# A change to a kernel

A Trainium2 kernel in Tile for eight cores. Each change is traced through the code before it is run; then its result is given, and at the end why.

## The inputs

From the reference program:

~~~python
kernel_name = 'mk_sandwich_d1_jaxref_r8_ff4196'
~~~

The reference program's inputs, by name, type and shape, before any split over the cores:

~~~text
L0_attn_x: bfloat16 [16, 512, 128]
L0_attn_Wq: bfloat16 [128, 128]
L0_attn_Wk: bfloat16 [128, 128]
L0_attn_Wv: bfloat16 [128, 128]
L0_attn_Wo: bfloat16 [128, 128]
L0_attn_W_down_kv: bfloat16 [128, 32]
L0_attn_W_up_k: bfloat16 [32, 128]
L0_attn_W_up_v: bfloat16 [32, 128]
L0_ffn_wq: bfloat16 [128, 128]
L0_ffn_wk: bfloat16 [128, 128]
L0_ffn_wv: bfloat16 [128, 128]
L0_ffn_wo: bfloat16 [128, 128]
L0_ffn_w_router: bfloat16 [128, 8]
L0_ffn_wg: bfloat16 [8, 128, 384]
L0_ffn_wu: bfloat16 [8, 128, 384]
L0_ffn_wd: bfloat16 [8, 384, 128]
L0_ffn_g1: bfloat16 [128]
L0_ffn_g2: bfloat16 [128]
~~~

## The kernel

This version passes the check below.

~~~python
import numpy as np
from concourse import mybir
F32 = mybir.dt.float32
BF16 = mybir.dt.bfloat16
F16 = mybir.dt.float16
ALU = mybir.AluOpType
ACTF = mybir.ActivationFunctionType
AX = mybir.AxisListType
P = "L0_attn_"
Q = "L0_ffn_"
def input_shard_spec():
    return {"L0_attn_x": (("core_a", "core_b", "hbm"), None, None)}
def _tables():
    k = np.arange(128)[:, None]
    q = np.arange(128)[None, :]
    cfix = np.minimum(1.0, np.exp(-2e-4 * (k - q)))
    p = np.arange(128)
    mask = ((p[:, None] % 32) // 8 == np.arange(4)[None, :]).astype(np.float64)
    ones = (p % 32 == 8).astype(np.float64)[:, None]
    first = np.concatenate([cfix, mask, ones], axis=1).astype(np.float32)
    inv = 1.0 / 10000.0 ** (np.arange(0, 8, 2, dtype=np.float32) / 8)
    ang = np.arange(512, dtype=np.float32)[None, :] * inv[p % 4][:, None]
    rope = np.concatenate([np.cos(ang), np.sin(ang)], axis=1).astype(np.float32)
    sel = np.zeros((128, 4, 128), np.float16)
    pat = np.zeros((128, 4, 128), np.float16)
    for i in range(4):
        for j in range(4):
            for d in range(8):
                sel[32 * i + 8 * j + d, j, 32 * i + d] = 1.0
                pat[32 * i + 8 * j + d, j, 32 * i + 8] = -0.35
    half = np.concatenate([np.eye(128, dtype=np.float16), sel.reshape(128, 512), pat.reshape(128, 512)], axis=1)
    return np.ascontiguousarray(first), np.ascontiguousarray(rope), np.ascontiguousarray(half)
def kernel(tc, ins, outs):
    nc = tc.nc
    V, G, A, T = nc.vector, nc.gpsimd, nc.scalar, nc.tensor
    out = outs[0]
    first_np, rope_np, half_np = _tables()
    d_first = nc.inline_tensor(first_np, name="tab_first")
    d_rope = nc.inline_tensor(rope_np, name="tab_rope")
    d_half = nc.inline_tensor(half_np, name="tab_half")
    from contextlib import ExitStack
    with ExitStack() as es:
        cp = es.enter_context(tc.sbuf_pool(name="const", bufs=1))
        wp = es.enter_context(tc.sbuf_pool(name="work", bufs=2))
        pp = es.enter_context(tc.psum_pool(name="psum", bufs=1))
        def ct(shape, dt, name):
            return cp.tile(shape, dt, name=name, tag=name)
        def wt(shape, dt, tag, bufs=2):
            return wp.tile(shape, dt, name=tag, tag=tag, bufs=bufs)
        PSB = {"sc": 2, "dg": 2, "pv": 1, "mm": 1}
        def ps(tag, shape, dt=F32):
            return pp.tile(shape, dt, name=tag, tag=tag, bufs=PSB[tag])
        nhalf = ct([128, 8], F32, "nhalf")
        G.memset(nhalf[:], -0.5)
        warm = ct([128, 1], F32, "warm")
        G.tensor_tensor(warm[:], nhalf[:, 0:1], nhalf[:, 0:1], ALU.mult)
        G.tensor_tensor(warm[:], warm[:], nhalf[:, 0:1], ALU.pow)
        tq = ct([128, 512], F32, "tq")
        G.iota(tq[:], pattern=[[1, 512]], base=-256, channel_multiplier=0, allow_small_or_imprecise_dtypes=True)
        E_ = ct([128, 1024], F32, "etab")
        Ep, Em = E_[:, 0:512], E_[:, 512:1024]
        A.activation(Ep, tq[:], ACTF.Exp, scale=1e-4)
        A.activation(Em, tq[:], ACTF.Exp, scale=-1e-4)
        xt = ct([128, 8, 128], BF16, "xt")
        xin = ins[P + "x"]
        def load_x(eng, b, h):
            eng.dma_start(
                out=xt[:, 4 * b + 2 * h : 4 * b + 2 * h + 2, :],
                in_=xin[b, 256 * h : 256 * h + 256, :].rearrange("(c p) d -> p c d", p=128),
            )
        tabi = ct([128, 128], F16, "tabi")
        ident = tabi[:]
        tab32 = ct([128, 133], F32, "tab32")
        tab16 = ct([128, 1024], F16, "tab16")
        wk = ct([128, 128], BF16, "wk")
        wv = ct([128, 128], BF16, "wv")
        wdn = ct([128, 32], BF16, "wdn")
        wq = ct([128, 128], BF16, "wq")
        wuk = ct([32, 128], BF16, "wuk")
        wuv = ct([32, 128], BF16, "wuv")
        load_x(nc.sync, 0, 0)
        load_x(nc.scalar, 0, 1)
        nc.sync.dma_start(out=wk[:], in_=ins[P + "Wk"][:, :])
        nc.scalar.dma_start(out=wv[:], in_=ins[P + "Wv"][:, :])
        nc.gpsimd.dma_start(out=tabi[:], in_=d_half[:, 0:128])
        nc.sync.dma_start(out=wdn[:], in_=ins[P + "W_down_kv"][:, :])
        nc.scalar.dma_start(out=wuk[:], in_=ins[P + "W_up_k"][:, :])
        nc.sync.dma_start(out=wq[:], in_=ins[P + "Wq"][:, :])
        nc.scalar.dma_start(out=tab32[:], in_=d_first[:, :])
        nc.sync.dma_start(out=wuv[:], in_=ins[P + "W_up_v"][:, :])
        cfix = tab32[:, 0:128]
        kmask = tab32[:, 128:132]
        onesr = tab32[:, 132:133]
        load_x(nc.sync, 1, 0)
        load_x(nc.sync, 1, 1)
        w2 = {}
        for n in ("wq", "wk", "wv"):
            w2[n] = ct([128, 128], BF16, "w2" + n)
            nc.sync.dma_start(out=w2[n][:], in_=ins[Q + n][:, :])
        wo1 = ct([128, 128], BF16, "wo1")
        wo2 = ct([128, 128], BF16, "wo2")
        for t, n in ((wo1, P + "Wo"), (wo2, Q + "wo")):
            src = ins[n][:, :].rearrange("(i j d) n -> j i d n", i=4, j=4)
            for j in range(4):
                nc.sync.dma_start(out=t[32 * j : 32 * j + 32, :], in_=src[j])
        rope = ct([128, 1024], F32, "rope")
        nc.sync.dma_start(out=rope[:], in_=d_rope[:, :])
        cosT, sinT = rope[:, 0:512], rope[:, 512:1024]
        nc.sync.dma_start(out=tab16[:], in_=d_half[:, 128:1152])
        gg = ct([128, 2], BF16, "gg")
        nc.sync.dma_start(out=gg[:, 0:1], in_=ins[Q + "g1"][:].rearrange("(p o) -> p o", o=1))
        nc.sync.dma_start(out=gg[:, 1:2], in_=ins[Q + "g2"][:].rearrange("(p o) -> p o", o=1))
        wr = ct([128, 8], BF16, "wr")
        nc.sync.dma_start(out=wr[:], in_=ins[Q + "w_router"][:, :])
        wg = ct([128, 8, 384], BF16, "wg")
        wu = ct([128, 8, 384], BF16, "wu")
        wd = ct([128, 8, 3, 128], BF16, "wd")
        nc.sync.dma_start(out=wg[:], in_=ins[Q + "wg"][:, :, :].rearrange("x d h -> d x h"))
        nc.sync.dma_start(out=wu[:], in_=ins[Q + "wu"][:, :, :].rearrange("x d h -> d x h"))
        for hc in range(3):
            nc.sync.dma_start(
                out=wd[:, :, hc, :], in_=ins[Q + "wd"][:, 128 * hc : 128 * hc + 128, :].rearrange("x p d -> p x d")
            )
        wuvp = ct([32, 4, 4, 8], BF16, "wuvp")
        wvp = ct([128, 4, 4, 8], BF16, "wvp")
        rot = {}
        gf = ct([128, 2], F32, "gf")
        acomp = ct([128, 32], F16, "acomp")
        v1s = {}
        for b in range(2):
            v1s[b] = ct([128, 4, 16, 9], F16, "v1%d" % b)
            G.memset(v1s[b][:, :, :, 8:9], 1.0)
        def prep_first():
            wkv = ct([128, 128], F16, "wkv")
            wkvT = ct([128, 128], F16, "wkvT")
            V.tensor_tensor(wkv[:], wk[:], wv[:], ALU.add)
            pt = ps("mm", [128, 512], F16)
            T.transpose(pt[:, 0:128], wkv[:], ident)
            A.copy(wkvT[:], pt[:, 0:128])
            pm = ps("dg", [128, 512], F32)
            T.matmul(pm[:, 0:32], wkvT[:], wdn[:], start=True, stop=True)
            A.copy(acomp[:], pm[:, 0:32])
            G.tensor_copy(out=wuvp[:], in_=wuv[:].rearrange("p (i j d) -> p j i d", i=4, j=4))
        def prep_second():
            G.tensor_copy(out=wvp[:], in_=w2["wv"][:].rearrange("p (i j d) -> p j i d", i=4, j=4))
            for n in ("wq", "wk"):
                rot[n] = ct([128, 16, 8], BF16, "rot" + n)
                src = w2[n][:].rearrange("p (h e) -> p h e", e=8)
                G.tensor_scalar(rot[n][:, :, 0:4], src[:, :, 4:8], -1.0, None, ALU.mult)
                G.tensor_copy(out=rot[n][:, :, 4:8], in_=src[:, :, 0:4])
            G.tensor_copy(out=gf[:], in_=gg[:])
        recall = ct([128, 2, 2, 64], F32, "recall")
        def ln_stats(mv, srcs, tag):
            for c, s in enumerate(srcs):
                st = wt([128, 6], F32, "st", 4)
                V.bn_stats(st[:], s)
                V.bn_aggr(mv[:, c, :], st[:])
        def power(dst, src, n):
            G.tensor_tensor(dst, src, nhalf[:, 0:n], ALU.pow)
        x1 = ct([128, 8, 128], F32, "x1")
        yv = ct([128, 8, 128], F32, "yv")
        hv = ct([128, 8, 128], F32, "hv")
        res = ct([128, 8, 128], BF16, "res")
        SC1 = 1.0 / (float(np.sqrt(np.float32(128.0))) + 1e-8)
        SC2 = float(8 ** -0.5)
        def transpose_to(dst, src, n, scale=None, tag="mm", act=False):
            pt = ps(tag, [128, 512], F16)
            for c in range(n):
                T.transpose(pt[:, 128 * c : 128 * c + 128], src[:, c, :], ident)
            if act:
                A.activation(dst, pt[:, 0 : 128 * n], ACTF.Copy, scale=1.0 if scale is None else scale)
            elif scale is None:
                V.tensor_copy(out=dst, in_=pt[:, 0 : 128 * n])
            else:
                V.tensor_scalar(dst, pt[:, 0 : 128 * n], scale, None, ALU.mult)
        ynTs = {}
        L1 = {}
        def pre1(b):
            first = b == 0
            xb = xt[:, 4 * b : 4 * b + 4, :]
            mv = wt([128, 4, 2], F32, "mv")
            ln_stats(mv, [xb[:, c, :] for c in range(4)], "a")
            ve = wt([128, 4], F32, "ve")
            V.tensor_scalar(ve[:], mv[:, :, 1], 1e-5, None, ALU.add)
            r = wt([128, 4], F32, "r")
            power(r[:], ve[:], 4)
            xn = wt([128, 4, 128], F16, "xn")
            for c in range(4):
                eng = V if first else G
                eng.tensor_scalar(xn[:, c, :], xb[:, c, :], mv[:, c, 0:1], r[:, c : c + 1], ALU.subtract, ALU.mult)
            if first:
                prep_first()
            xnT = wt([128, 512], F16, "xnT")
            transpose_to(xnT[:], xn, 4, tag="mm")
            pl = ps("sc" if first else "mm", [128, 512], F32)
            T.matmul(pl[0:32, :], acomp[:], xnT[:], start=True, stop=True)
            latT = wt([32, 512], F16, "latT")
            if first:
                A.copy(latT[:], pl[0:32, :])
            else:
                V.tensor_copy(out=latT[:], in_=pl[0:32, :])
            qq = [wt([128, 512], F16, "qs0"), wt([128, 512], F16, "qs1")]
            kms = [wt([128, 4, 512], F16, "km0"), wt([128, 4, 512], F16, "km1")]
            pq = ps("sc" if first else "mm", [128, 512], F32)
            T.matmul(pq[:], wq[:], xnT[:], start=True, stop=True)
            V.tensor_tensor(qq[0][:], pq[:], Em, ALU.mult)
            pk = ps("dg" if first else "mm", [128, 512], F32)
            T.matmul(pk[:], wuk[:], latT[:], start=True, stop=True)
            kc0 = wt([128, 512], F16, "kc0")
            V.tensor_tensor(kc0[:], pk[:], Ep, ALU.mult)
            kc1 = wt([128, 512], F16, "kc1")
            meng = V if first else G
            meng.tensor_scalar(kms[0][:, 0, :], kc0[:], kmask[:, 0:1], None, ALU.mult)
            V.tensor_tensor(kc1[:], pk[:], Em, ALU.mult)
            meng.tensor_scalar(kms[1][:, 0, :], kc1[:], kmask[:, 0:1], None, ALU.mult)
            V.tensor_tensor(qq[1][:], pq[:], Ep, ALU.mult)
            pv_ = ps("mm", [128, 512], F32)
            for c in range(4):
                T.matmul(pv_[:, 128 * c : 128 * c + 128], latT[:, 128 * c : 128 * c + 128], wuvp[:].rearrange("p a b c -> p (a b c)"), start=True, stop=True)
            v1 = v1s[b]
            V.tensor_copy(out=v1[:].rearrange("p c s e -> p (c s) e")[:, :, 0:8], in_=pv_[:].rearrange("p (a e) -> p a e", e=8))
            for j in range(1, 4):
                for s, kc in ((0, kc0), (1, kc1)):
                    G.tensor_scalar(kms[s][:, j, :], kc[:], kmask[:, j : j + 1], None, ALU.mult)
            o1 = wt([128, 4, 128], F16, "o")
            L1[b] = dict(kk=kms, qq=qq, v1=v1, o1=o1)
        OFF = [[(0, 128, 384), (1, 0, 128)], [(1, 256, 256), (2, 0, 256)], [(2, 384, 128), (3, 0, 384)]]
        def attn1(b, j):
            d = L1[b]
            kk, qq, v1, o1 = d["kk"], d["qq"], d["v1"], d["o1"]
            hh, jj = j // 2, j % 2
            if jj == 0:
                d["pv"] = ps("pv", [128, 4, 8, 9], F32)
                d["n"] = 0
            pv = d["pv"]
            def pvmm(src, qc, c, i):
                T.matmul(pv[:, qc, jj * 4 + i, :], src, v1[:, c, j * 4 + i, :], start=(d["n"] == 0), stop=(d["n"] >= 96), skip_group_check=True)
                d["n"] += 1
            dgs = wt([128, 4, 512], F32, "dgs", 2)
            for i in range(4):
                rows = slice(32 * i, 32 * i + 32)
                dg = ps("dg", [128, 512], F32)
                for c in range(4):
                    cs = slice(128 * c, 128 * c + 128)
                    T.matmul(dg[:, cs], kk[0][rows, j, cs], qq[0][rows, cs], start=True, stop=True)
                V.tensor_tensor(
                    dgs[:, i, :].rearrange("p (c q) -> p c q", q=128), dg[:].rearrange("p (c q) -> p c q", q=128),
                    cfix.unsqueeze(1).to_broadcast([128, 4, 128]), ALU.mult,
                )
            for bk in range(3):
                for ip in range(2):
                    sc = ps("sc", [128, 2, 512], F32)
                    for u in range(2):
                        i = 2 * ip + u
                        rows = slice(32 * i, 32 * i + 32)
                        off = 0
                        for c, qs, w in OFF[bk]:
                            s = 0 if qs > 128 * c else 1
                            T.matmul(sc[:, u, off : off + w], kk[s][rows, j, 128 * c : 128 * c + 128], qq[s][rows, qs : qs + w], start=True, stop=True)
                            off += w
                    pr = wt([128, 2, 512], BF16, "pr", 4)
                    A.activation(pr[:], sc[:], ACTF.Exp, scale=SC1)
                    for u in range(2):
                        off = 0
                        for c, qs, w in OFF[bk]:
                            for k in range(w // 128):
                                pvmm(pr[:, u, off : off + 128], qs // 128 + k, c, 2 * ip + u)
                                off += 128
            prd = wt([128, 4, 512], BF16, "prd", 2)
            A.activation(prd[:], dgs[:], ACTF.Exp, scale=SC1)
            for i in range(4):
                for c in range(4):
                    pvmm(prd[:, i, 128 * c : 128 * c + 128], c, c, i)
            if jj == 1:
                rc = recall[:, 0, b, 32 * hh : 32 * hh + 32].rearrange("p (q s) -> p q s", q=4)
                V.reciprocal(rc, pv[:, :, :, 8])
                V.tensor_tensor(
                    o1[:].rearrange("p c (h s e) -> p c h s e", h=2, e=8)[:, :, hh],
                    pv[:, :, :, 0:8], rc.unsqueeze(3).to_broadcast([128, 4, 8, 8]), ALU.mult,
                )
        def post1(b):
            xb = xt[:, 4 * b : 4 * b + 4, :]
            o1 = L1[b]["o1"]
            oT = wt([128, 512], F16, "oT")
            transpose_to(oT[:], o1, 4)
            pa = ps("mm", [128, 512], F32)
            for c in range(4):
                T.matmul(pa[:, 128 * c : 128 * c + 128], oT[:, 128 * c : 128 * c + 128], wo1[:], start=True, stop=True)
            mv = wt([128, 4, 2], F32, "mv")
            ln_stats(mv, [pa[:, 128 * c : 128 * c + 128] for c in range(4)], "b")
            ve = wt([128, 4], F32, "ve")
            G.tensor_scalar(ve[:], mv[:, :, 1], 1e-5, None, ALU.add)
            r = wt([128, 4], F32, "r")
            power(r[:], ve[:], 4)
            t1 = wt([128, 4, 128], F32, "t1")
            for c in range(4):
                V.tensor_scalar(t1[:, c, :], pa[:, 128 * c : 128 * c + 128], mv[:, c, 0:1], r[:, c : c + 1], ALU.subtract, ALU.mult)
            x1b = x1[:, 4 * b : 4 * b + 4, :]
            V.tensor_tensor(x1b, t1[:], xb, ALU.add)
            mv2 = wt([128, 4, 2], F32, "mv2")
            ln_stats(mv2, [x1b[:, c, :] for c in range(4)], "c")
            ve2 = wt([128, 2, 4], F32, "ve2")
            G.tensor_scalar(ve2[:, 0, :], mv2[:, :, 1], 1e-5, None, ALU.add)
            G.tensor_scalar(ve2[:, 1, :], mv2[:, :, 1], 1.0 + 1e-6, 1e-11, ALU.mult, ALU.add)
            r2 = wt([128, 2, 4], F32, "r2")
            power(r2[:].rearrange("p a b -> p (a b)"), ve2[:].rearrange("p a b -> p (a b)"), 8)
            yn = wt([128, 4, 128], F16, "yn")
            for c in range(4):
                V.tensor_scalar(yn[:, c, :], x1b[:, c, :], mv2[:, c, 0:1], r2[:, 1, c : c + 1], ALU.subtract, ALU.mult)
                G.tensor_scalar(yv[:, 4 * b + c, :], x1b[:, c, :], mv2[:, c, 0:1], r2[:, 0, c : c + 1], ALU.subtract, ALU.mult)
            ynT = wt([128, 512], F16, "ynT")
            transpose_to(ynT[:], yn, 4, gf[:, 0:1])
            ynTs[b] = ynT
        hnTs = {}
        L2 = {}
        def pre2(b):
            ynT = ynTs[b]
            rp = {}
            for n in ("wk", "wq"):
                pa = ps("mm", [128, 512], F32)
                T.matmul(pa[:], w2[n][:], ynT[:], start=True, stop=True)
                ta = wt([128, 512], F32, "ta")
                V.tensor_tensor(ta[:], pa[:], cosT, ALU.mult)
                pb = ps("mm", [128, 512], F32)
                T.matmul(pb[:], rot[n][:].rearrange("p a b -> p (a b)"), ynT[:], start=True, stop=True)
                tb = wt([128, 512], F32, "tb")
                V.tensor_tensor(tb[:], pb[:], sinT, ALU.mult)
                z = wt([128, 512], F16, "rp" + n)
                V.tensor_tensor(z[:], ta[:], tb[:], ALU.add)
                rp[n] = z
            kmx = wt([128, 1], F32, "kmx")
            V.tensor_reduce(kmx[:], rp["wk"][:], AX.X, ALU.max, apply_absolute_value=True)
            mst = wt([128, 512], F16, "mst")
            V.tensor_scalar(mst[:], tab16[:, 512:1024], kmx[:, 0:1], None, ALU.mult)
            qab = wt([128, 512], F16, "qab")
            V.scalar_tensor_tensor(qab[:], rp["wq"][:], -1.0, rp["wq"][:], ALU.mult, ALU.max)
            kx = wt([128, 4, 512], F16, "kx")
            qx = wt([128, 4, 512], F16, "qx")
            for j in range(4):
                sel = tab16[:, 128 * j : 128 * j + 128]
                pe_ = ps("mm", [128, 512], F32)
                T.matmul(pe_[:], sel, rp["wk"][:], start=True, stop=True)
                V.tensor_scalar(kx[:, j, :], pe_[:], onesr, None, ALU.add)
                pe_ = ps("mm", [128, 512], F32)
                T.matmul(pe_[:], sel, rp["wq"][:], start=True, stop=False)
                T.matmul(pe_[:], mst[:, 128 * j : 128 * j + 128], qab[:], start=False, stop=True)
                V.tensor_copy(out=qx[:, j, :], in_=pe_[:])
            pv_ = ps("mm", [128, 512], F32)
            for c in range(4):
                T.matmul(pv_[:, 128 * c : 128 * c + 128], ynT[:, 128 * c : 128 * c + 128], wvp[:].rearrange("p a b c -> p (a b c)"), start=True, stop=True)
            v2 = wt([128, 4, 16, 9], F16, "v2")
            G.memset(v2[:, :, :, 8:9], 1.0)
            V.tensor_copy(out=v2[:].rearrange("p c s e -> p (c s) e")[:, :, 0:8], in_=pv_[:].rearrange("p (a e) -> p a e", e=8))
            hnTs[b] = wt([128, 512], F16, "hnT")
            L2[b] = dict(kx=kx, qx=qx, v2=v2)
        def attn2(b, qh):
            kx, qx, v2 = L2[b]["kx"], L2[b]["qx"], L2[b]["v2"]
            hnT = hnTs[b]
            if True:
                q0 = 256 * qh
                banks = []
                for c in range(2 * qh + 1):
                    banks.append([(c, 0, 0, 256), (c, 1, 256, 256)])
                    banks.append([(c, 2, 0, 256), (c, 3, 256, 256)])
                cl = 2 * qh + 1
                banks.append([(cl, j, 128 * j, 128) for j in range(4)])
                pv = ps("pv", [128, 2, 16, 9], F32)
                started = False
                for bk in banks:
                    for ip in range(2):
                        sc = ps("sc", [128, 2, 512], F32)
                        for u in range(2):
                            i = 2 * ip + u
                            rows = slice(32 * i, 32 * i + 32)
                            for c, j, off, w in bk:
                                qs = q0 + 256 - w
                                T.matmul(sc[:, u, off : off + w], kx[rows, j, 128 * c : 128 * c + 128], qx[rows, j, qs : qs + w], start=True, stop=True)
                        pr = wt([128, 2, 512], BF16, "pr", 4)
                        A.activation(pr[:], sc[:], ACTF.Exp, scale=SC2)
                        c0, _, _, w0 = bk[0]
                        n = len(bk)
                        if c0 >= 2 * qh:
                            dv = pr[:].rearrange("p u (n w) -> p u n w", n=n)[:, :, :, 0:128]
                            G.affine_select(
                                out=dv, in_=dv, pattern=[[0, 2], [0, n], [1, 128]], compare_op=ALU.is_ge, fill=0.0, base=0, channel_multiplier=-1
                            )
                        for u in range(2):
                            i = 2 * ip + u
                            for c, j, off, w in bk:
                                for qi in range(2):
                                    if qi < 2 - w // 128:
                                        continue
                                    o = off + 128 * (qi - (2 - w // 128))
                                    T.matmul(
                                        pv[:, qi, j * 4 + i, :], pr[:, u, o : o + 128], v2[:, c, j * 4 + i, :],
                                        start=not started, stop=(c == 2 * qh + qi), skip_group_check=True,
                                    )
                                    started = True
                rc = recall[:, 1, b, 32 * qh : 32 * qh + 32].rearrange("p (q s) -> p q s", q=2)
                V.reciprocal(rc, pv[:, :, :, 8])
                o2 = wt([128, 2, 128], F16, "o2")
                V.tensor_tensor(
                    o2[:].rearrange("p c (s e) -> p c s e", e=8),
                    pv[:, :, :, 0:8], rc.unsqueeze(3).to_broadcast([128, 2, 16, 8]), ALU.mult,
                )
                oT = wt([128, 256], F16, "o2T")
                transpose_to(oT[:], o2, 2)
                pa = ps("mm", [128, 512], F32)
                for c in range(2):
                    T.matmul(pa[:, 128 * c : 128 * c + 128], oT[:, 128 * c : 128 * c + 128], wo2[:], start=True, stop=True)
                ch = 4 * b + 2 * qh
                hb = hv[:, ch : ch + 2, :]
                V.tensor_tensor(hb, pa[:, 0:256].rearrange("p (c d) -> p c d", d=128), yv[:, ch : ch + 2, :], ALU.add)
                mv = wt([128, 2, 2], F32, "mvh")
                ln_stats(mv, [hb[:, c, :] for c in range(2)], "d")
                ms = wt([128, 2], F32, "ms")
                V.tensor_tensor(ms[:], mv[:, :, 0], mv[:, :, 0], ALU.mult)
                V.scalar_tensor_tensor(ms[:], ms[:], 1e-6, mv[:, :, 1], ALU.add, ALU.add)
                rr = wt([128, 2], F32, "rr")
                power(rr[:], ms[:], 2)
                hn = wt([128, 2, 128], F16, "hn")
                for c in range(2):
                    V.tensor_scalar(hn[:, c, :], hb[:, c, :], rr[:, c : c + 1], None, ALU.mult)
                transpose_to(hnT[:, q0 : q0 + 256], hn, 2, gf[:, 1:2])
        def moe(b):
            hnT = hnTs[b]
            pl = ps("mm", [128, 512], F32)
            for c in range(4):
                T.matmul(pl[:, 8 * c : 8 * c + 8], hnT[:, 128 * c : 128 * c + 128], wr[:], start=True, stop=True)
            lg = wt([128, 4, 8], F32, "lg")
            V.tensor_copy(out=lg[:], in_=pl[:, 0:32].rearrange("p (c x) -> p c x", x=8))
            m1 = wt([128, 4], F32, "m1")
            V.tensor_reduce(m1[:], lg[:], AX.X, ALU.max)
            m1b = m1[:].unsqueeze(2).to_broadcast([128, 4, 8])
            ld = wt([128, 4, 8], F32, "ld")
            V.tensor_tensor(ld[:], lg[:], m1b, ALU.subtract)
            eq = wt([128, 4, 8], F32, "eq")
            V.tensor_scalar(eq[:], ld[:], 0.0, -1e30, ALU.is_ge, ALU.mult)
            V.tensor_tensor(eq[:], eq[:], ld[:], ALU.add)
            m2 = wt([128, 4], F32, "m2")
            V.tensor_reduce(m2[:], eq[:], AX.X, ALU.max)
            sl = wt([128, 4, 8], F32, "sl")
            V.tensor_tensor(sl[:], ld[:], m2[:].unsqueeze(2).to_broadcast([128, 4, 8]), ALU.is_ge)
            ex = wt([128, 4, 8], F32, "ex")
            A.activation(ex[:], ld[:], ACTF.Exp)
            V.tensor_tensor(ex[:], ex[:], sl[:], ALU.mult)
            sm = wt([128, 4], F32, "sm")
            V.tensor_reduce(sm[:], ex[:], AX.X, ALU.add)
            V.reciprocal(sm[:], sm[:])
            cb = wt([128, 4, 8], F16, "cb")
            V.tensor_tensor(cb[:], ex[:], sm[:].unsqueeze(2).to_broadcast([128, 4, 8]), ALU.mult)
            acc = ps("pv", [128, 4, 128], F32)
            for x in range(8):
                pc = ps("mm", [128, 512], F32)
                for c in range(4):
                    T.matmul(pc[:, 128 * c : 128 * c + 128], cb[:, c, x : x + 1].to_broadcast([128, 128]), ident, start=True, stop=True)
                xs = wt([128, 512], F16, "xs")
                V.tensor_tensor(xs[:], hnT[:], pc[:], ALU.mult)
                for hc in range(3):
                    hs = slice(128 * hc, 128 * hc + 128)
                    gu = ps("sc", [128, 2, 512], F32)
                    T.matmul(gu[:, 0, :], wg[:, x, hs], hnT[:], start=True, stop=True)
                    T.matmul(gu[:, 1, :], wu[:, x, hs], xs[:], start=True, stop=True)
                    sg = wt([128, 512], F16, "sg", 3)
                    A.activation(sg[:], gu[:, 0, :], ACTF.Silu)
                    hh = wt([128, 512], F16, "hh", 3)
                    V.tensor_tensor(hh[:], sg[:], gu[:, 1, :], ALU.mult)
                    for c in range(4):
                        T.matmul(
                            acc[:, c, :], hh[:, 128 * c : 128 * c + 128], wd[:, x, hc, :],
                            start=(x == 0 and hc == 0 and c == 0), stop=(x == 7 and hc == 2), skip_group_check=True,
                        )
            hb = hv[:, 4 * b : 4 * b + 4, :]
            f = wt([128, 4, 128], F32, "f")
            V.tensor_tensor(f[:], acc[:], hb, ALU.add)
            mv = wt([128, 4, 2], F32, "mv")
            ln_stats(mv, [f[:, c, :] for c in range(4)], "e")
            ve = wt([128, 4], F32, "ve")
            G.tensor_scalar(ve[:], mv[:, :, 1], 1e-5, None, ALU.add)
            r = wt([128, 4], F32, "r")
            power(r[:], ve[:], 4)
            for c in range(4):
                V.tensor_scalar(f[:, c, :], f[:, c, :], mv[:, c, 0:1], r[:, c : c + 1], ALU.subtract, ALU.mult)
            V.tensor_tensor(res[:, 4 * b : 4 * b + 4, :], f[:], x1[:, 4 * b : 4 * b + 4, :], ALU.add)
        pre1(0)
        attn1(0, 0)
        pre1(1)
        prep_second()
        for j in range(1, 4):
            attn1(0, j)
        attn1(1, 0)
        post1(0)
        pre2(0)
        for j in range(1, 4):
            attn1(1, j)
        attn2(0, 0)
        post1(1)
        pre2(1)
        attn2(0, 1)
        attn2(1, 0)
        attn2(1, 1)
        moe(0)
        moe(1)
        every = ct([128, 8, 1024], BF16, "every")
        with tc.collective(replica_groups=[list(range(8))], shared_outs=[every[:]], sems=1) as cc:
            (recv,) = cc.sems
            cc.remote_dma_broadcast_einops(every[:], res[:].rearrange("p c d -> p (c d)"), remote_sem=recv, repeat="R p f -> S p R f")
            cc.wait_inc(recv, 16, acquire=[every[:]])
        ov = out[:, :, :].rearrange("(r b) (c p) d -> p r b c d", b=2, p=128)
        ev = every[:].rearrange("p r (b c d) -> p r b c d", b=2, d=128)
        for r in range(8):
            eng = nc.sync if r % 2 == 0 else nc.scalar
            eng.dma_start(out=ov[:, r].rearrange("p b c d -> p (b c) d") if False else ov[:, r], in_=ev[:, r])
~~~

## The check

Each version is built for the chip and then run in the instruction-level simulator with its race detector on. The run must end, and the outputs must be finite and agree with the reference within bounds. A version can fail by a data race, a semaphore race, a deadlock, NaN or inf, wrong values, a read of memory that it has not written, or a refusal by the build. The simulator fills memory that was never written with NaN and refuses most reads of bytes that still belong to an earlier tile. Tile gives a tile its slot at its first write; tiles of one tag take their slots in the order in which the code first writes them, while other ready work may be reordered; a deadlock over slots is found when the kernel is built.

## Change 1, to the kernel above

~~~diff
--- before.py
+++ after.py
@@ -47,7 +47,7 @@
             return cp.tile(shape, dt, name=name, tag=name)
         def wt(shape, dt, tag, bufs=2):
             return wp.tile(shape, dt, name=tag, tag=tag, bufs=bufs)
-        PSB = {"sc": 2, "dg": 2, "pv": 1, "mm": 1}
+        PSB = {"sc": 2, "pv": 1, "mm": 2, "acc": 1}
         def ps(tag, shape, dt=F32):
             return pp.tile(shape, dt, name=tag, tag=tag, bufs=PSB[tag])
         nhalf = ct([128, 8], F32, "nhalf")
@@ -137,7 +137,7 @@
             pt = ps("mm", [128, 512], F16)
             T.transpose(pt[:, 0:128], wkv[:], ident)
             A.copy(wkvT[:], pt[:, 0:128])
-            pm = ps("dg", [128, 512], F32)
+            pm = ps("mm", [128, 512], F32)
             T.matmul(pm[:, 0:32], wkvT[:], wdn[:], start=True, stop=True)
             A.copy(acomp[:], pm[:, 0:32])
             G.tensor_copy(out=wuvp[:], in_=wuv[:].rearrange("p (i j d) -> p j i d", i=4, j=4))
@@ -160,7 +160,8 @@
         x1 = ct([128, 8, 128], F32, "x1")
         yv = ct([128, 8, 128], F32, "yv")
         hv = ct([128, 8, 128], F32, "hv")
-        res = ct([128, 8, 128], BF16, "res")
+        res = [ct([128, 2, 128], BF16, "res%d" % k) for k in range(4)]
+        every = [ct([128, 8, 256], BF16, "every%d" % k) for k in range(4)]
         SC1 = 1.0 / (float(np.sqrt(np.float32(128.0))) + 1e-8)
         SC2 = float(8 ** -0.5)
         def transpose_to(dst, src, n, scale=None, tag="mm", act=False):
@@ -187,7 +188,8 @@
             xn = wt([128, 4, 128], F16, "xn")
             for c in range(4):
                 eng = V if first else G
-                eng.tensor_scalar(xn[:, c, :], xb[:, c, :], mv[:, c, 0:1], r[:, c : c + 1], ALU.subtract, ALU.mult)
+                last = eng.tensor_scalar(xn[:, c, :], xb[:, c, :], mv[:, c, 0:1], r[:, c : c + 1], ALU.subtract, ALU.mult)
+            L1["xn%d" % b] = last.ins
             if first:
                 prep_first()
             xnT = wt([128, 512], F16, "xnT")
@@ -204,16 +206,22 @@
             pq = ps("sc" if first else "mm", [128, 512], F32)
             T.matmul(pq[:], wq[:], xnT[:], start=True, stop=True)
             V.tensor_tensor(qq[0][:], pq[:], Em, ALU.mult)
-            pk = ps("dg" if first else "mm", [128, 512], F32)
+            pk = ps("mm", [128, 512], F32)
             T.matmul(pk[:], wuk[:], latT[:], start=True, stop=True)
             kc0 = wt([128, 512], F16, "kc0")
-            V.tensor_tensor(kc0[:], pk[:], Ep, ALU.mult)
             kc1 = wt([128, 512], F16, "kc1")
-            meng = V if first else G
-            meng.tensor_scalar(kms[0][:, 0, :], kc0[:], kmask[:, 0:1], None, ALU.mult)
-            V.tensor_tensor(kc1[:], pk[:], Em, ALU.mult)
-            meng.tensor_scalar(kms[1][:, 0, :], kc1[:], kmask[:, 0:1], None, ALU.mult)
-            V.tensor_tensor(qq[1][:], pq[:], Ep, ALU.mult)
+            if first:
+                V.scalar_tensor_tensor(kms[0][:, 0, :], pk[:], kmask[:, 0:1], Ep, ALU.mult, ALU.mult)
+                V.tensor_tensor(qq[1][:], pq[:], Ep, ALU.mult)
+                V.scalar_tensor_tensor(kms[1][:, 0, :], pk[:], kmask[:, 0:1], Em, ALU.mult, ALU.mult)
+                V.tensor_tensor(kc0[:], pk[:], Ep, ALU.mult)
+                V.tensor_tensor(kc1[:], pk[:], Em, ALU.mult)
+            else:
+                V.tensor_tensor(kc0[:], pk[:], Ep, ALU.mult)
+                G.tensor_scalar(kms[0][:, 0, :], kc0[:], kmask[:, 0:1], None, ALU.mult)
+                V.tensor_tensor(kc1[:], pk[:], Em, ALU.mult)
+                G.tensor_scalar(kms[1][:, 0, :], kc1[:], kmask[:, 0:1], None, ALU.mult)
+                V.tensor_tensor(qq[1][:], pq[:], Ep, ALU.mult)
             pv_ = ps("mm", [128, 512], F32)
             for c in range(4):
                 T.matmul(pv_[:, 128 * c : 128 * c + 128], latT[:, 128 * c : 128 * c + 128], wuvp[:].rearrange("p a b c -> p (a b c)"), start=True, stop=True)
@@ -224,22 +232,19 @@
                     G.tensor_scalar(kms[s][:, j, :], kc[:], kmask[:, j : j + 1], None, ALU.mult)
             o1 = wt([128, 4, 128], F16, "o")
             L1[b] = dict(kk=kms, qq=qq, v1=v1, o1=o1)
-        OFF = [[(0, 128, 384), (1, 0, 128)], [(1, 256, 256), (2, 0, 256)], [(2, 384, 128), (3, 0, 384)]]
+        OFF = [[(0, 128, 384), (2, 384, 128)], [(1, 256, 256), (2, 0, 256)], [(1, 0, 128), (3, 0, 384)]]
         def attn1(b, j):
             d = L1[b]
             kk, qq, v1, o1 = d["kk"], d["qq"], d["v1"], d["o1"]
-            hh, jj = j // 2, j % 2
-            if jj == 0:
-                d["pv"] = ps("pv", [128, 4, 8, 9], F32)
-                d["n"] = 0
-            pv = d["pv"]
+            pv = ps("pv", [128, 4, 4, 9], F32)
+            done = []
             def pvmm(src, qc, c, i):
-                T.matmul(pv[:, qc, jj * 4 + i, :], src, v1[:, c, j * 4 + i, :], start=(d["n"] == 0), stop=(d["n"] >= 96), skip_group_check=True)
-                d["n"] += 1
+                T.matmul(pv[:, qc, i, :], src, v1[:, c, j * 4 + i, :], start=(len(done) == 0), stop=(len(done) >= 48), skip_group_check=True)
+                done.append(1)
             dgs = wt([128, 4, 512], F32, "dgs", 2)
             for i in range(4):
                 rows = slice(32 * i, 32 * i + 32)
-                dg = ps("dg", [128, 512], F32)
+                dg = ps("mm", [128, 512], F32)
                 for c in range(4):
                     cs = slice(128 * c, 128 * c + 128)
                     T.matmul(dg[:, cs], kk[0][rows, j, cs], qq[0][rows, cs], start=True, stop=True)
@@ -271,13 +276,12 @@
             for i in range(4):
                 for c in range(4):
                     pvmm(prd[:, i, 128 * c : 128 * c + 128], c, c, i)
-            if jj == 1:
-                rc = recall[:, 0, b, 32 * hh : 32 * hh + 32].rearrange("p (q s) -> p q s", q=4)
-                V.reciprocal(rc, pv[:, :, :, 8])
-                V.tensor_tensor(
-                    o1[:].rearrange("p c (h s e) -> p c h s e", h=2, e=8)[:, :, hh],
-                    pv[:, :, :, 0:8], rc.unsqueeze(3).to_broadcast([128, 4, 8, 8]), ALU.mult,
-                )
+            rc = recall[:, 0, b, 16 * j : 16 * j + 16].rearrange("p (q s) -> p q s", q=4)
+            V.reciprocal(rc, pv[:, :, :, 8])
+            V.tensor_tensor(
+                o1[:].rearrange("p c (j s e) -> p c j s e", j=4, e=8)[:, :, j],
+                pv[:, :, :, 0:8], rc.unsqueeze(3).to_broadcast([128, 4, 4, 8]), ALU.mult,
+            )
         def post1(b):
             xb = xt[:, 4 * b : 4 * b + 4, :]
             o1 = L1[b]["o1"]
@@ -422,92 +426,112 @@
                 for c in range(2):
                     V.tensor_scalar(hn[:, c, :], hb[:, c, :], rr[:, c : c + 1], None, ALU.mult)
                 transpose_to(hnT[:, q0 : q0 + 256], hn, 2, gf[:, 1:2])
-        def moe(b):
-            hnT = hnTs[b]
+        def moe(b, h, tail):
+            hnT = hnTs[b][:, 256 * h : 256 * h + 256]
             pl = ps("mm", [128, 512], F32)
-            for c in range(4):
+            for c in range(2):
                 T.matmul(pl[:, 8 * c : 8 * c + 8], hnT[:, 128 * c : 128 * c + 128], wr[:], start=True, stop=True)
-            lg = wt([128, 4, 8], F32, "lg")
-            V.tensor_copy(out=lg[:], in_=pl[:, 0:32].rearrange("p (c x) -> p c x", x=8))
-            m1 = wt([128, 4], F32, "m1")
+            lg = wt([128, 2, 8], F32, "lg")
+            V.tensor_copy(out=lg[:], in_=pl[:, 0:16].rearrange("p (c x) -> p c x", x=8))
+            m1 = wt([128, 2], F32, "m1")
             V.tensor_reduce(m1[:], lg[:], AX.X, ALU.max)
-            m1b = m1[:].unsqueeze(2).to_broadcast([128, 4, 8])
-            ld = wt([128, 4, 8], F32, "ld")
+            m1b = m1[:].unsqueeze(2).to_broadcast([128, 2, 8])
+            ld = wt([128, 2, 8], F32, "ld")
             V.tensor_tensor(ld[:], lg[:], m1b, ALU.subtract)
-            eq = wt([128, 4, 8], F32, "eq")
+            eq = wt([128, 2, 8], F32, "eq")
             V.tensor_scalar(eq[:], ld[:], 0.0, -1e30, ALU.is_ge, ALU.mult)
             V.tensor_tensor(eq[:], eq[:], ld[:], ALU.add)
-            m2 = wt([128, 4], F32, "m2")
+            m2 = wt([128, 2], F32, "m2")
             V.tensor_reduce(m2[:], eq[:], AX.X, ALU.max)
-            sl = wt([128, 4, 8], F32, "sl")
-            V.tensor_tensor(sl[:], ld[:], m2[:].unsqueeze(2).to_broadcast([128, 4, 8]), ALU.is_ge)
-            ex = wt([128, 4, 8], F32, "ex")
+            sl = wt([128, 2, 8], F32, "sl")
+            V.tensor_tensor(sl[:], ld[:], m2[:].unsqueeze(2).to_broadcast([128, 2, 8]), ALU.is_ge)
+            ex = wt([128, 2, 8], F32, "ex")
             A.activation(ex[:], ld[:], ACTF.Exp)
             V.tensor_tensor(ex[:], ex[:], sl[:], ALU.mult)
-            sm = wt([128, 4], F32, "sm")
+            sm = wt([128, 2], F32, "sm")
             V.tensor_reduce(sm[:], ex[:], AX.X, ALU.add)
             V.reciprocal(sm[:], sm[:])
-            cb = wt([128, 4, 8], F16, "cb")
-            V.tensor_tensor(cb[:], ex[:], sm[:].unsqueeze(2).to_broadcast([128, 4, 8]), ALU.mult)
-            acc = ps("pv", [128, 4, 128], F32)
+            cb = wt([128, 2, 8], F16, "cb")
+            V.tensor_tensor(cb[:], ex[:], sm[:].unsqueeze(2).to_broadcast([128, 2, 8]), ALU.mult)
+            acc = ps("acc", [128, 2, 128], F32)
             for x in range(8):
-                pc = ps("mm", [128, 512], F32)
-                for c in range(4):
-                    T.matmul(pc[:, 128 * c : 128 * c + 128], cb[:, c, x : x + 1].to_broadcast([128, 128]), ident, start=True, stop=True)
-                xs = wt([128, 512], F16, "xs")
-                V.tensor_tensor(xs[:], hnT[:], pc[:], ALU.mult)
+                if x % 2 == 0:
+                    pc = ps("mm", [128, 2, 256], F32)
+                    for u in range(2):
+                        for c in range(2):
+                            T.matmul(pc[:, u, 128 * c : 128 * c + 128], cb[:, c, x + u : x + u + 1].to_broadcast([128, 128]), ident, start=True, stop=True)
+                    xs = wt([128, 2, 256], F16, "xs")
+                    V.tensor_tensor(xs[:], hnT.unsqueeze(1).to_broadcast([128, 2, 256]), pc[:], ALU.mult)
                 for hc in range(3):
                     hs = slice(128 * hc, 128 * hc + 128)
-                    gu = ps("sc", [128, 2, 512], F32)
-                    T.matmul(gu[:, 0, :], wg[:, x, hs], hnT[:], start=True, stop=True)
-                    T.matmul(gu[:, 1, :], wu[:, x, hs], xs[:], start=True, stop=True)
-                    sg = wt([128, 512], F16, "sg", 3)
-                    A.activation(sg[:], gu[:, 0, :], ACTF.Silu)
-                    hh = wt([128, 512], F16, "hh", 3)
-                    V.tensor_tensor(hh[:], sg[:], gu[:, 1, :], ALU.mult)
-                    for c in range(4):
+                    gu = ps("mm", [128, 2, 256], F32)
+                    T.matmul(gu[:, 0, :], wg[:, x, hs], hnT, start=True, stop=True)
+                    T.matmul(gu[:, 1, :], wu[:, x, hs], xs[:, x % 2, :], start=True, stop=True)
+                    hh = wt([128, 256], F16, "hh", 4)
+                    if tail:
+                        sg = wt([128, 256], F16, "sg", 4)
+                        A.activation(sg[:], gu[:, 0, :], ACTF.Silu)
+                        V.tensor_tensor(hh[:], sg[:], gu[:, 1, :], ALU.mult)
+                    else:
+                        th = wt([128, 256], F32, "th", 4)
+                        A.activation(th[:], gu[:, 0, :], ACTF.Tanh, scale=0.5)
+                        V.scalar_tensor_tensor(th[:], th[:], 1.0, gu[:, 0, :], ALU.add, ALU.mult)
+                        V.scalar_tensor_tensor(hh[:], th[:], 0.5, gu[:, 1, :], ALU.mult, ALU.mult)
+                    for c in range(2):
                         T.matmul(
                             acc[:, c, :], hh[:, 128 * c : 128 * c + 128], wd[:, x, hc, :],
                             start=(x == 0 and hc == 0 and c == 0), stop=(x == 7 and hc == 2), skip_group_check=True,
                         )
-            hb = hv[:, 4 * b : 4 * b + 4, :]
-            f = wt([128, 4, 128], F32, "f")
+            ch = 4 * b + 2 * h
+            hb = hv[:, ch : ch + 2, :]
+            f = wt([128, 2, 128], F32, "f")
             V.tensor_tensor(f[:], acc[:], hb, ALU.add)
-            mv = wt([128, 4, 2], F32, "mv")
-            ln_stats(mv, [f[:, c, :] for c in range(4)], "e")
-            ve = wt([128, 4], F32, "ve")
-            G.tensor_scalar(ve[:], mv[:, :, 1], 1e-5, None, ALU.add)
-            r = wt([128, 4], F32, "r")
-            power(r[:], ve[:], 4)
-            for c in range(4):
+            mv = wt([128, 2, 2], F32, "mvf")
+            ln_stats(mv, [f[:, c, :] for c in range(2)], "e")
+            ve = wt([128, 2], F32, "vef")
+            V.tensor_scalar(ve[:], mv[:, :, 1], 1e-5, None, ALU.add)
+            r = wt([128, 2], F32, "rf")
+            power(r[:], ve[:], 2)
+            for c in range(2):
                 V.tensor_scalar(f[:, c, :], f[:, c, :], mv[:, c, 0:1], r[:, c : c + 1], ALU.subtract, ALU.mult)
-            V.tensor_tensor(res[:, 4 * b : 4 * b + 4, :], f[:], x1[:, 4 * b : 4 * b + 4, :], ALU.add)
+            V.tensor_tensor(res[2 * b + h][:], f[:], x1[:, ch : ch + 2, :], ALU.add)
+        def send(cc, k):
+            cc.remote_dma_broadcast_einops(every[k][:], res[k][:].rearrange("p c d -> p (c d)"), remote_sem=cc.sems[k], repeat="R p f -> S p R f")
+        def store(cc, k):
+            cc.wait_inc(cc.sems[k], 16, acquire=[every[k][:]])
+            b, h = k // 2, k % 2
+            for c in range(2):
+                ov = out[:, 256 * h + 128 * c : 256 * h + 128 * c + 128, :].rearrange("(r b) p d -> b p r d", b=2)
+                eng = nc.sync if c == 0 else nc.scalar
+                eng.dma_start(out=ov[b], in_=every[k][:, :, 128 * c : 128 * c + 128])
         pre1(0)
         attn1(0, 0)
-        pre1(1)
+        with tc.issue_after(L1["xn0"]):
+            pre1(1)
         prep_second()
         for j in range(1, 4):
             attn1(0, j)
-        attn1(1, 0)
         post1(0)
         pre2(0)
+        attn1(1, 0)
+        attn2(0, 0)
         for j in range(1, 4):
             attn1(1, j)
-        attn2(0, 0)
         post1(1)
         pre2(1)
         attn2(0, 1)
         attn2(1, 0)
+        cc = es.enter_context(tc.collective(replica_groups=[list(range(8))], shared_outs=[e[:] for e in every], sems=4))
+        moe(0, 0, False)
+        send(cc, 0)
         attn2(1, 1)
-        moe(0)
-        moe(1)
-        every = ct([128, 8, 1024], BF16, "every")
-        with tc.collective(replica_groups=[list(range(8))], shared_outs=[every[:]], sems=1) as cc:
-            (recv,) = cc.sems
-            cc.remote_dma_broadcast_einops(every[:], res[:].rearrange("p c d -> p (c d)"), remote_sem=recv, repeat="R p f -> S p R f")
-            cc.wait_inc(recv, 16, acquire=[every[:]])
-        ov = out[:, :, :].rearrange("(r b) (c p) d -> p r b c d", b=2, p=128)
-        ev = every[:].rearrange("p r (b c d) -> p r b c d", b=2, d=128)
-        for r in range(8):
-            eng = nc.sync if r % 2 == 0 else nc.scalar
-            eng.dma_start(out=ov[:, r].rearrange("p b c d -> p (b c) d") if False else ov[:, r], in_=ev[:, r])
+        moe(0, 1, False)
+        store(cc, 0)
+        send(cc, 1)
+        moe(1, 0, True)
+        store(cc, 1)
+        send(cc, 2)
+        moe(1, 1, True)
+        store(cc, 2)
+        send(cc, 3)
+        store(cc, 3)
~~~

### Trace

1. Hunks in order.
 - `PSB` becomes sc 2, pv 1, mm 2, acc 1; tag `dg` is gone.
 - `pm` in `prep_first` and `pk` in `pre1` move to `mm`.
 - `res` and `every` become four tiles each, [128,2,128] and [128,8,256] BF16, made early.
 - `pre1` records `L1["xn%d" % b] = last.ins`; its first branch builds `kms[.][:, 0, :]` straight from `pk`.
 - `OFF` is regrouped; `attn1` takes one `pv` [128,4,4,9] per j, uses `mm` for `dg`, and normalises at every j.
 - `moe(b, h, tail)` works on 256 columns, with `pc`/`gu` in `mm`, `acc` in its own tag, and Tanh or Silu.
 - `send`/`store` replace the single broadcast: four semaphores, stores per quarter.
 - The call order changes, and `pre1(1)` is under `tc.issue_after`.

2. PSUM total. An `sc` tile is 2*512*4 = 4096 B, two banks, times 2 slots = 4. `pv` is 576 B in `attn1` and 1152 B in `attn2`, one bank. `mm` is 2 and `acc` is 1 (2*128*4 = 1024 B). 4+1+2+1 = 8 banks of 8. No `ps("dg"` call is left, so no key lookup fails.

3. SBUF. `res` was 2048 B and is 4*512 = 2048 B; `every` was 16384 B and is 4*4096 B. In the work pool `hh` goes 3*1024 to 4*512, `sg` likewise, `th` adds 4*1024, and `f` drops from 2*2048 to 2*1024. The net is -1024-1024+4096-2048 = 0, apart from a few tiny statistic tiles that shrink or appear. Space closes.

4. Slots of `mm` in `pre1(1)`. Order: transpose `pt`, `pl`, `pq`, `pk`, `pv_`. Does `pk` trap `pq`? `pq` holds one slot and `pk` the other; `pv_` needs one of the two, and that of `pq` is freed by `V.tensor_tensor(qq[1][:], pq[:], Ep, ALU.mult)`, which needs only `pq`. No reader of `pq` waits for `pv_`. In `pre1(0)`, `pl` and `pq` use `sc`, and `pt`, `pm`, the next `pt`, `pk` and `pv_` use `mm`; each is read by V or A without needing a later `mm` tile. No cycle.

5. First-branch arithmetic. `V.scalar_tensor_tensor(kms[0][:, 0, :], pk[:], kmask[:, 0:1], Ep, ALU.mult, ALU.mult)` gives (pk*mask)*Ep, the old kc0*mask without an intermediate rounding. It has one PSUM tensor, one SBUF tensor and an SBUF pointer scalar. The Trainium skill's PSUM page allows one tensor input from PSUM, and pointer scalars do not count. `kc0` and `kc1` are still written before G reads them for j = 1..3.

6. `OFF`. Pairs (c, q block): bank 0 gives (0,1),(0,2),(0,3),(2,3); bank 1 gives (1,2),(1,3),(2,0),(2,1); bank 2 gives (1,0),(3,0),(3,1),(3,2). Those are all 12 off-diagonal pairs, each bank 512 columns. `s = 0 if qs > 128 * c else 1`: (2,384) has 384 > 256, s = 0; (1,0) has s = 1. The `pvmm` walk uses the same `OFF[bk]` order, so offsets match.

7. Accumulation in `pv`. 48 off-diagonal calls precede 16 diagonal ones, so `len(done)` runs 0..63; start falls only on 0 and stop on 48..63, the last write of each (qc, i). Could one start harm the others? The first matmul clears the whole bank over four quadrants; each later region finds bits clear and overwrites, then adds. That is the skill's first idiom for groups sharing a bank, with disjoint columns. `pv` has one slot, and its next holder waits for both the reciprocal and the multiply.

8. Output of `attn1`. `rc` is recall columns 16j..16j+15 viewed as [128,4,4]; `pv[:, :, :, 8]` is [128,4,4]. `o1` viewed as `(j s e)` puts head i of j at column 32j+8i, equal to the old 64hh+8(4jj+i). For j = 3 recall ends at 64, in range. `post1` reads `o1` after all four j.

9. Row tiles. `dg` of i = 0..3 uses rows 32i and alternates the two `mm` slots. Could two row tiles write one bank together? i = 2 reuses the bank of i = 0 only after V has read that tile, so the earlier matmuls have finished. In `sc`, u selects the bank and each bank sees one row group per tile.

10. Call order. `attn1(1,0)` now closes its own `pv`, so `attn2(0,0)` may follow. `attn2(0,0)` needs `pre2(0)`, which stands before it. `moe(0,0)` reads columns 0..255 of `hnTs[0]`, written by `attn2(0,0)`; `moe(0,1)` reads 256..511, from `attn2(0,1)`; both `moe(1,.)` follow `attn2(1,1)`. `hnT` has two slots for two batches.

11. `issue_after(L1["xn0"])`. `L1 = {}` is defined before `pre1` runs, and string keys do not collide with 0 and 1. For b = 0, `last` is a V instruction; the edges make V work of `pre1(1)` follow it. Nothing in that `xn` work depends on `pre1(1)`, so no cycle arises.

12. `moe` loop. At x = 0 `pc` [128,2,256] takes 2048 B, one bank, and holds the weights of experts 0 and 1; `xs` is made once and read at x = 0 and x = 1 through `xs[:, x % 2, :]`. At x = 6 it covers 6 and 7. `pc` is freed by the `xs` multiply, so the `gu` tiles can cycle.
 `gu` now puts two groups in one bank, both with start=True. Does the second start spoil the first? It clears bits, not data, and the first group is already finished. A, V and TensorE then share that bank: PSUM collisions are a hazard for any two engines, but Tile serialises same-bank pairs of one tensor, and V's reads here also wait on `sg` or `th`.

13. Tanh form. `th` = tanh(g/2); (th+1)*g, then *0.5*u, equals silu(g)*u. Each of the two V instructions has one PSUM tensor input. `th` is written by A before V reads it. `acc` starts once at x = 0, hc = 0, c = 0, and its second half overwrites on clear bits. `f` reads it before the next `moe` takes the slot.

14. Sends. `res[2*b+h]` is written whole by the last V add of `moe(b,h)`, and `send(cc, k)` with k = 0..3 comes after that `moe` each time. Each `every[k]` has one broadcast and its own semaphore `cc.sems[k]`, so increments of two sends cannot meet one wait. `wait_inc(..., 16)` was right for a broadcast from the same eight ranks of a [128,1024] source; the source is now [128,256], with the same ranks and rearrangement string. Whether the count depends on bytes is not printed; nothing in the lines makes it do so.

15. Can waits lock cores? Order on each core: send 0, wait 0, send 1, wait 1, send 2, wait 2, send 3, wait 3. All cores run the same order, and send k never depends on wait k itself. Stores queued on the scalar engine can delay ACT until peer data arrive, but the peers' sends precede their own such waits. How the scheduler pins a wait behind its send is outside the printed lines; the traced order has no cycle.

16. Stores. `ov` for (h, c) selects tokens 256h+128c.. and splits `(r b)`, giving [b,p,r,d]; `ov[b]` is [128,8,128], like `every[k][:, :, 128c:128c+128]`. For k = 3, c = 1 the tokens are 384..511 of b = 1. 4*2 stores cover every element once, after the acquire.

17. Weighing. Slots, banks, indices and arithmetic all close. The riskiest new access is the read of `every[k]` while later broadcasts are in flight; it closes on separate tiles and `cc.wait_inc(cc.sems[k], 16, acquire=[every[k][:]])`. What remains is the collective held open across compute, whose internals are not shown. The forecast is a pass.

Verdict before the run: it passes the check (chance of passing: 80 in 100).

### Result

The version passed the check.

## Why change 1 passed

A near version deadlocked:

~~~text
concourse.bass_interp.DeadlockException: Deadlock detected!
Tile pv_1135 (needed by I-1144, InstMatmult from kernel.py::402) is waiting for a slot of tag 'pv' (without tag= or offset=, a tile's tag is its name) of pool 'psum' (bufs=1); all of that tag's slots are held by pv_1001.
Tile pr_1209 (needed by I-1210, InstActivation from kernel.py::387) is waiting for a slot of tag 'pr' (without tag= or offset=, a tile's tag is its name) of pool 'work' (bufs=4); all of that tag's slots are held by pr_1141, pr_1157, pr_1173, pr_1189.
[cut]
~~~

From that version to this one:

~~~diff
--- before.py
+++ after.py
@@ -237,12 +237,9 @@
             d = L1[b]
             kk, qq, v1, o1 = d["kk"], d["qq"], d["v1"], d["o1"]
-            hh, jj = j // 2, j % 2
-            if jj == 0:
-                d["pv"] = ps("pv", [128, 4, 8, 9], F32)
-                d["n"] = 0
-            pv = d["pv"]
+            pv = ps("pv", [128, 4, 4, 9], F32)
+            done = []
             def pvmm(src, qc, c, i):
-                T.matmul(pv[:, qc, jj * 4 + i, :], src, v1[:, c, j * 4 + i, :], start=(d["n"] == 0), stop=(d["n"] >= 96), skip_group_check=True)
-                d["n"] += 1
+                T.matmul(pv[:, qc, i, :], src, v1[:, c, j * 4 + i, :], start=(len(done) == 0), stop=(len(done) >= 48), skip_group_check=True)
+                done.append(1)
             dgs = wt([128, 4, 512], F32, "dgs", 2)
             for i in range(4):
@@ -280,11 +277,10 @@
                 for c in range(4):
                     pvmm(prd[:, i, 128 * c : 128 * c + 128], c, c, i)
-            if jj == 1:
-                rc = recall[:, 0, b, 32 * hh : 32 * hh + 32].rearrange("p (q s) -> p q s", q=4)
-                V.reciprocal(rc, pv[:, :, :, 8])
-                V.tensor_tensor(
-                    o1[:].rearrange("p c (h s e) -> p c h s e", h=2, e=8)[:, :, hh],
-                    pv[:, :, :, 0:8], rc.unsqueeze(3).to_broadcast([128, 4, 8, 8]), ALU.mult,
-                )
+            rc = recall[:, 0, b, 16 * j : 16 * j + 16].rearrange("p (q s) -> p q s", q=4)
+            V.reciprocal(rc, pv[:, :, :, 8])
+            V.tensor_tensor(
+                o1[:].rearrange("p c (j s e) -> p c j s e", j=4, e=8)[:, :, j],
+                pv[:, :, :, 0:8], rc.unsqueeze(3).to_broadcast([128, 4, 4, 8]), ALU.mult,
+            )
         def post1(b):
             xb = xt[:, 4 * b : 4 * b + 4, :]
~~~

The place that could most easily have broken is the single `pv` slot under the new call order: `attn1(1, 0)`, `attn2(0, 0)`, then `for j in range(1, 4): attn1(1, j)`. `PSB` gives `pv` one slot, and `attn2` takes a `pv` tile of its own. The version holds because `pv = ps("pv", [128, 4, 4, 9], F32)` now stands in every `attn1` call, and the reciprocal and multiply follow at every j. So `attn1(1, 0)` finishes reading its tile and the slot is free before `attn2(0, 0)` first writes one.

The near version took the tile at `if jj == 0` and read it out only at `if jj == 1`. The tile of `attn1(1, 0)` therefore stayed live until `attn1(1, 1)`, which the code places after `attn2(0, 0)`. `attn1(1, 1)` adds to that same tile and needs no new `pv` slot, but tiles of one tag are first written in code order, so its `pr` tiles stand behind those of `attn2(0, 0)`, and neither could go on. The message shows it: `pv_1135` waits and `pv_1001` holds all slots. The message's lines 387 and 402 lie 15 apart, as `A.activation(pr[:], sc[:], ACTF.Exp, scale=SC2)` and the `T.matmul(` into `pv` do in `attn2`, so the waiter is `attn2(0, 0)`, the first `attn2` in code order, behind `attn1(1, 0)`. The `pr` line closes the cycle: the four written `pr` tiles of `attn2(0, 0)` have matmuls that need `pv_1135`, so no `pr` slot comes free for the tiles behind them.

The starting kernel had the same two-call tile, but `attn1(1, 1)` preceded `attn2(0, 0)`, with only `post1(0)` and `pre2(0)` between. The rule is the checker's slot order, from the message and the check's text.

On a chip. No chip run of this version is shown, and a pass in the simulator leaves that open.

The trace in hindsight. The forecast was right. Step 10 decided it: "`attn1(1,0)` now closes its own `pv`", resting on the one-slot count in step 7; step 17 then named `every[k]` as the riskiest instead.

Step 15 is false in "Order on each core: send 0, wait 0, send 1, wait 1": `cc.wait_inc` here executes nothing and holds no engine. The stores that read `every[k]` wait for 16; the sends are not queued behind these waits.

Step 14 left open "Whether the count depends on bytes"; it does not, since each of eight senders adds 2, giving 16. Recounted and correct: 8 PSUM banks, 12 off-diagonal pairs, 48 plus 16 calls, 8 stores. The pass settles the collective held open across compute, for the checker only.

To carry over. When calls are reordered around a pool tag with one slot, check for each tile of that tag that its last read comes, in code order, before the next tile's first write; a tile kept across two calls with another user of the tag between them can deadlock if the second call's work stands behind that user's, as it did here through the `pr` tiles.
